# A change to a kernel

A Trainium2 kernel in Tile. Each change is traced through the code before it is run; then its result is given, and at the end why.

## The inputs

From the reference program:

~~~python
kernel_name = 'mk_recurrent_d2_jaxref_r8_9585d6'
~~~

The reference program's inputs, by name, type and shape:

~~~text
L0_attn_x: float32 [4, 512, 128]
L0_attn_Wq: float32 [128, 1024]
L0_attn_Wk: float32 [128, 1024]
L0_attn_Wv: float32 [128, 1024]
L0_attn_Wo: float32 [1024, 128]
L0_attn_betas: float32 [1, 16, 1, 64]
L0_attn_memory0: float32 [1, 16, 64, 64]
L0_attn_z0: float32 [1, 16, 1, 64]
L0_ffn_Wr: float32 [128, 8]
L0_ffn_Wg: float32 [8, 128, 64]
L0_ffn_Wu: float32 [8, 128, 64]
L0_ffn_Wd: float32 [8, 64, 128]
L0_ffn_Sg: float32 [128, 128]
L0_ffn_Su: float32 [128, 128]
L0_ffn_Sd: float32 [128, 128]
L0_ffn_expert_bias: float32 [8]
L1_attn_Wq: float32 [128, 128]
L1_attn_bq: float32 [128]
L1_attn_Wk: float32 [128, 128]
L1_attn_bk: float32 [128]
L1_attn_Wv: float32 [128, 128]
L1_attn_bv: float32 [128]
L1_attn_Wo: float32 [128, 128]
L1_attn_bo: float32 [128]
L1_attn_phase_modulators: float32 [16, 16]
L1_attn_interference_weights: float32 [16]
L1_ffn_wg1: float32 [128, 32]
L1_ffn_bg1: float32 [32]
L1_ffn_wg2: float32 [32, 8]
L1_ffn_w_in: float32 [8, 128, 256]
L1_ffn_w_out: float32 [8, 256, 128]
~~~

## The kernel

This version passes the check below. Parts that the changes do not touch are left out, as marked.

~~~python
import math
from contextlib import ExitStack
from types import SimpleNamespace
import numpy as np
import concourse.bass as bass
import concourse.tile as tile
from concourse import bass_isa, mybir
from concourse.masks import make_identity
from concourse._compat import with_exitstack
F32 = mybir.dt.float32
I32 = mybir.dt.int32
BF16 = mybir.dt.bfloat16
# ... lines 13 to 16 left out
PSUM = bass.MemoryType.PSUM
P = 128
B, S, D = 4, 512, 128
# ... lines 20 to 60 left out
class Kernel:
# ... lines 62 to 244 left out
        half, t = (pool.tile([P, n], F32, name=f"{w}{name}") for w in ("half", "newt"))
# ... lines 246 to 252 left out
        for _ in range(3):
# ... lines 254 to 256 left out
    def norm_scale(self, mv, rstd, tiles, root=True):
# ... lines 258 to 279 left out
        bufs = 4 if self.four else 3
# ... lines 281 to 291 left out
        for at in range(0, 96, 32):
# ... lines 293 to 380 left out
                at = pool.tile([P, 4, 2, NE], F32, name=name("at", b), tag="at", bufs=2)
# ... lines 382 to 470 left out
    def attn0(self, xnT, g0, stack, between):
# ... lines 472 to 618 left out
        def attend(n):
# ... lines 620 to 631 left out
            both = pool.tile([P, 2, 2, 4], F32, name=f"rd{n}", tag="rd")
            sums = both[:, 0]
            self.vec1(nc.vector.tensor_scalar_max(sums, heads(ps)[:, :, :, DK], SUM_MIN / 2))
            t = pool.tile([P, 4, 2, DK], F32, name=f"t2{n}", tag="t2")
            divided(ps, over(t), both[:, 1], sums)
            self.vec1(nc.vector.tensor_tensor(self.sums0, both, self.sums0, ALU.max))
# ... lines 638 to 729 left out
    def begin_ffn1(self, pool, psum, layer, rooms=False):
# ... lines 731 to 736 left out
        xnT, acc, xn, hid, out = {}, {}, {}, {}, {}
# ... lines 738 to 745 left out
            before = pool.tile([P, P], BF16, name="before")
# ... lines 747 to 831 left out
            at = pool.tile([P, 4, 2, NE], F32, name=name("at", b), tag="at", bufs=2)
# ... lines 833 to 853 left out
        def down(b, e):
            h, eo = out[b, e], narrow("eo", b, e)
            if e == 0:
                acc[b] = self.of_batch("g", layer, b)
# ... lines 858 to 863 left out
            for k in range(4):
                w = gw[:, b * 4 + k, e : e + 1]
                if e == 0:
                    self.vec1(v.tensor_scalar_mul(acc[b][:, k, :], eo[:, k, :], w))
                else:
                    self.vec1(v.scalar_tensor_tensor(
                        acc[b][:, k, :], eo[:, k, :], w, acc[b][:, k, :], ALU.mult, ALU.add
# ... lines 871 to 936 left out
        def fetch(b, at, n=1):
            if at == 0:
                acc[b] = self.of_batch("g", layer, b)
                got[b] = acc[b], (
# ... lines 941 to 949 left out
        def joined(b, part):
# ... lines 951 to 954 left out
            else:
                self.vec1(v.tensor_add(acc[b], *got[b]))
# ... lines 957 to 959 left out
        )}, xnT=xnT, acc=acc)
    def ffn1(self, first, between, begun=False):
        late = None
        steps = [(b, e) for b in range(B) for e in range(NE)]
        if begun:
# ... lines 965 to 967 left out
        for at, (b, e) in enumerate(steps):
            up, down = (first.up2, first.down2) if begun and b else (first.up, first.down)
            if not begun or 0 < at < len(steps) - 1:
# ... lines 971 to 979 left out
    def gate1(self, pool, acc, name):
        t = pool.tile([P, 4, D], F32, name=f"th{name}", tag="pr1", bufs=2)
        self.act1(t, acc, AF.Tanh, scale=0.5)
        self.pool1(self.nc.gpsimd.tensor_scalar(t, t, 0.5, 0.5, ALU.mult, ALU.add))
        self.pool1(self.nc.gpsimd.tensor_mul(acc, acc, t))
# ... lines 985 to 1002 left out
        of = {}
# ... lines 1004 to 1022 left out
        one, n3 = place[:, 0:1], SCALE1**3
# ... lines 1024 to 1038 left out
        of = self.heads1(pool, keep)
# ... lines 1040 to 1046 left out
        row = pool.tile([n, 1], F32, name="row")
# ... lines 1048 to 1085 left out
        ps = psum.tile([P, 2, WL * H1], F32, name="ownp", tag="t")
# ... lines 1087 to 1348 left out
        at = VALUES + (k * H1 + h) * STRIP - 9 * slot
# ... lines 1350 to 1356 left out
        src, row, full = now["table"], 4 * S, 8 * S
# ... lines 1358 to 1374 left out
        two = slice(2 * half, 2 * half + 2)
# ... lines 1376 to 1378 left out
        v, two = self.nc.vector, slice(2 * half, 2 * half + 2)
# ... lines 1380 to 1388 left out
    def bank1(self, b, mm):
        now, psum = self.now1[b], self.a1p
        def pe():
            out = [
                psum.tile([P, S], F32, name=f"b1_{b}_{mm}_{o}", tag="mix", bufs=2)
# ... lines 1394 to 1410 left out
    def sums1(self, b, mm):
        psum = self.a1p
        def pe():
            ps = psum.tile([P, S], F32, name=f"den{b}_{mm}", tag="mix", bufs=2)
# ... lines 1415 to 1423 left out
        def rest(ps):
            t = self.inv1[b, mm] = self.a1.tile([P, S], F32, name=f"inv{b}_{mm}", tag="inv", bufs=1)
            def inverse(half):
                self.vec1(self.nc.vector.reciprocal(t[:, half], ps[:, half]))
            if b == B - 1:
                return inverse(slice(0, S))
            inverse(slice(0, S // 2))
            return lambda: inverse(slice(S // 2, S))
        return pe, rest
    def quotients1(self, b, mm, x):
        psum = self.a1p
        def pe():
            out = []
            for o in range(2):
                ps = psum.tile([P, S], F32, name=f"mix{b}_{mm}_{x}_{o}", tag="mix", bufs=2)
                rows = slice(o * 64, o * 64 + 64)
                self.mm1(
                    ps, lhsT=self.to_mix[rows, x, mm].rearrange("p q r -> p (q r)"),
                    rhs=self.inv1[b, mm][rows], start=True, stop=True,
                )
                out.append(ps)
            return out
        def rest(out):
            for o in range(2):
                m = 2 * mm + o
                t = self.a1.tile([P, S], F32, name=f"pr{b}_{m}_{x}", tag=f"pr{x}", bufs=4 - 2 * x)
                self.vec1(self.nc.vector.tensor_mul(t, self.banks1[b, m, x], out[o]))
                if x == 0:
                    self.prod1[b, m] = t
                else:
                    self.pool1(
                        self.nc.gpsimd.tensor_add(self.prod1[b, m], self.prod1[b, m], t)
                    )
        return pe, rest
    def output1(self, b, g1):
        nc, psum = self.nc, self.a1p
        def pe():
            po = psum.tile([P, 4, D], F32, name=f"po1_{b}", tag="mix", bufs=2)
            for k in range(4):
                for m in range(4):
                    self.mm1(
                        po[:, k, :], lhsT=self.prod1[b, m][:, k * P : (k + 1) * P],
                        rhs=self.wo_rep[:, m], start=(m == 0), stop=(m == 3),
                    )
            return po
        def rest(po):
            y = self.a1.tile([P, 4, D], F32, name=f"y{b}", tag="pr1", bufs=2)
            self.vec1(nc.vector.tensor_tensor(y, po, bc(self.b1["o"], 1, 4), ALU.add))
            self.pool1(nc.gpsimd.tensor_mul(y, y, g1[b]))
            self.pool1(nc.gpsimd.tensor_add(y, y, self.x[:, b * 4 : b * 4 + 4, :]))
            for k in range(4):
                self.dma1(self.tiles_of(self.out, b * 4 + k), y[:, k])
        return pe, rest
    def large1(self, flag):
        nc, pool, bounds, nb = self.nc, self.a1, self.bounds, 2 * B * H1
        v = nc.vector
        every = pool.tile([P, nb + 2], F32, name="every", bufs=1)
        def first():
            self.vec1(v.tensor_reduce(bounds[:, nb : nb + 1], self.sums0[:, 0], AX.XY, ALU.max))
            self.vec1(v.tensor_reduce(
                bounds[:, nb + 1 : nb + 2], self.sums0[:, 1], AX.XY, ALU.max
            ))
            self.pool1(nc.gpsimd.partition_all_reduce(every, bounds, P, bass_isa.ReduceOp.max))
        def second():
            big = pool.tile([P, B * H1], F32, name="big", bufs=1)
            self.vec1(v.tensor_mul(big, every[:, 0 : B * H1], every[:, B * H1 : nb]))
            most = pool.tile([P, 1], F32, name="most")
            self.vec1(v.tensor_reduce(most, big, AX.X, ALU.max))
            large = pool.tile([P, 1], F32, name="large")
            self.vec1(v.tensor_reduce(large, every[:, 0 : B * H1], AX.X, ALU.max))
            bad = pool.tile([P, 4], F32, name="bad")
            for k, (value, limit) in enumerate((
                (most, (LIMIT / SCALE1) ** 2), (every[:, nb : nb + 1], SUM_MAX),
                (every[:, nb + 1 : nb + 2], 1.0 / SUM_MIN), (large, BIG),
            )):
                self.vec1(v.tensor_scalar(bad[:, k : k + 1], value, limit, None, ALU.is_gt))
            self.vec1(v.tensor_reduce(most, bad, AX.X, ALU.max))
            self.vec1(v.tensor_copy(flag, most))
        return first, second
    def end1(self, b, g1):
        nc, pool, psum = self.nc, self.a1, self.a1p
        v = nc.vector
        y = pool.tile([P, 4, D], F32, name="ye", tag="pr1", bufs=2)
        x = self.x[:, b * 4 : b * 4 + 4, :]
        self.pool1(nc.gpsimd.tensor_mul(y, g1[b], bc(self.b1["o"], 1, 4)))
        self.pool1(nc.gpsimd.tensor_add(y, y, x))
# ... lines 1510 to 1516 stand in the diff
            for k in range(4):
                self.mm1(
                    out[k // 2][:, k % 2, 0:D], lhsT=self.prod1[b, m][:, cols(k)],
                    rhs=self.wo_rep[:, m], start=(m == 0), stop=False,
                )
        def sums(j):
            for x in range(2):
                for half in range(2):
                    self.mm1(
                        den[half * 64 : half * 64 + 64, j],
                        lhsT=self.to_den[:, x, 3].rearrange("p q w -> p (q w)"),
                        rhs=self.banks1[b, 3, x][:, cols(2 * half + j)],
                        start=(x == 0), stop=(x == 1),
                    )
        def inverse(j):
# ... lines 1532 to 1538 stand in the diff
            for x in range(2):
                for half in range(2):
                    rows = slice(half * 64, half * 64 + 64)
                    self.mm1(
# ... lines 1543 to 1548 stand in the diff
                        t[:, half, x], self.banks1[b, 3, x][:, cols(2 * half + j)], ps[half][:, x]
                    ))
        def output(k):
            po, t = out[k // 2][:, k % 2, 0:D], prods[k % 2][:, k // 2]
            for x in range(2):
                self.mm1(
                    po, lhsT=t[:, x], rhs=self.wo_rep[:, 3], start=False, stop=(x == 1),
                )
            r = pool.tile([P, D], F32, name=f"re{k}", tag="re", bufs=1)
            self.vec1(v.tensor_mul(r, po, g1[b][:, k]))
            self.vec1(v.tensor_add(y[:, k], r, y[:, k]))
            self.dma1(self.tiles_of(self.out, b * 4 + k), y[:, k])
# ... lines 1561 to 1567 stand in the diff
    def alone(self, b):
        self.alone1 = self.first1[0][:, 0].rearrange("p (m x r) -> p m x r", m=2, x=2)
        for half in range(2):
            for m in range(2):
                for x in range(2):
                    self.dma1(
                        self.alone1[half * 64 : half * 64 + 64, m, x],
                        self.to_mix[m * 64 : m * 64 + 64, x, 1].rearrange("p q r -> p (q r)"),
                    )
    def sums_alone(self, b):
        def pe():
            ps = self.a1p.tile([P, S], F32, name=f"dena{b}", tag="mix", bufs=2)
            for x in range(2):
                for half in range(2):
                    self.mm1(
                        ps[half * 64 : half * 64 + 64, 0 : S // 2],
                        lhsT=self.to_den[:, x, 2].rearrange("p q w -> p (q w)"),
                        rhs=self.banks1[b, 2, x][:, half * S // 2 : (half + 1) * S // 2],
                        start=(x == 0), stop=(x == 1),
                    )
            return ps
        def rest(ps):
            t = self.inv1[b, 2] = self.a1.tile([P, S], F32, name=f"inva{b}", tag="bank0", bufs=3)
            self.vec1(self.nc.vector.reciprocal(t[:, 0 : S // 2], ps[:, 0 : S // 2]))
        return pe, rest
    def quotients_alone(self, b):
        def pe():
            out = [
                self.a1p.tile([P, 2, S // 2], F32, name=f"mixa{b}_{half}", tag="mix", bufs=2)
                for half in range(2)
            ]
            for x in range(2):
                for half in range(2):
                    rows = slice(half * 64, half * 64 + 64)
                    self.mm1(
                        out[half][:, x], lhsT=self.alone1[rows, 0, x],
                        rhs=self.inv1[b, 2][rows, 0 : S // 2], start=True, stop=True,
                    )
            return out
        def rest(out):
            ts = [
                self.a1.tile([P, S], F32, name=f"pra{b}_{x}", tag=f"pr{x}", bufs=4 - 2 * x)
                for x in range(2)
            ]
            for half, ps in enumerate(out):
                at = slice(half * S // 2, (half + 1) * S // 2)
                for x in range(2):
                    self.vec1(self.nc.vector.tensor_mul(
                        ts[x][:, at], self.banks1[b, 2, x][:, at], ps[:, x]
                    ))
                self.pool1(self.nc.gpsimd.tensor_add(ts[0][:, at], ts[0][:, at], ts[1][:, at]))
            self.prod1[b, 2] = ts[0]
        return pe, rest
    def scores1(self, i, psum, tag, bufs):
        b, m, k = i // 16, i // 4 % 4, i % 4
        now = self.now1[b]
        out = [
            psum.tile([P, 2, S], F32, name=f"s{i}_{pair}", tag=tag, bufs=bufs)
            for pair in range(2)
        ]
        for r in range(4):
            rows = slice(r % 2 * HALF, r % 2 * HALF + HALF)
            self.mm1(
                out[r // 2][:, r % 2], lhsT=now["k", m][rows, r // 2, k * P : (k + 1) * P],
                rhs=now["q", m][rows, r // 2], start=True, stop=True,
            )
        return out
    def function1(self, i, f, src, place=None):
        out = []
        for pair in range(2):
            if place is not None:
                t = place[:, 2 * pair : 2 * pair + 2]
            else:
                t = self.a1.tile([P, 2, S], F32, name=f"e{f}_{i}_{pair}", tag=f"e{f}", bufs=4)
            if f == 0:
                self.act1(t, src[pair], AF.Exp, scale=SCALE1 * A)
            elif i and pair and i % 16 in RELIEVED[i // 16 == B - 1]:
                self.vec1(self.nc.vector.tensor_mul(t, src[pair], src[pair]))
            else:
                self.act1(t, src[pair], AF.Square)
# ... lines 1648 to 1655 left out
    def attn1(self, xnT, g1, rest):
# ... lines 1657 to 1660 left out
        ) as self.a1p:
# ... lines 1662 to 1666 left out
            def over_keys(i, f, ex):
                b, m, k = i // 16, i // 4 % 4, i % 4
                if k == 0 and f == 0:
                    accs[b, m] = psum.tile([P, S], F32, name=f"acc{b}_{m}", tag="acc", bufs=2)
# ... lines 1671 to 1718 left out
            for i in range(n):
# ... lines 1720 to 1738 left out
                chunks = [mixing(b, t)] + [
                    x for fb, at in ((b + 1, t), (b + 2, t - 16)) if fb < B
                    for x in self.prepared1(fb, xnT, psum, ("mix", 2)).get(at, [])
# ... lines 1742 to 1974 left out
    def head1(self, pool, psum, name, n, b, h, comb):
        nc = self.nc
        u, rows = h // 4, slice((h % 4) * 32, (h % 4) * 32 + D1)
        ps = psum.tile([P, S], F32, name=f"s{name}", tag="s")
# ... lines 1979 to 1982 left out
        acc = pool.tile([P, S], F32, name=f"acc{name}", tag="acc")
        for w0 in range(0, WL, WC):
# ... lines 1985 to 2005 left out
            for w in range(WC):
                if w0 + w == 0:
                    nc.vector.tensor_scalar_mul(acc, ex[:, w, :], den[:, w : w + 1])
                else:
                    nc.vector.scalar_tensor_tensor(
                        acc, ex[:, w, :], den[:, w : w + 1], acc, ALU.mult, ALU.add
                    )
        pt = psum.tile([P, 4, P], F32, name=f"pt{name}", tag="pt")
        for k in range(4):
            nc.tensor.transpose(pt[:, k, :], acc[:, k * P : (k + 1) * P], self.ident)
# ... lines 2016 to 2025 left out
    def run(self):
# ... lines 2027 to 2121 left out
        for b, at, then in ((2, 20, 33), (3, 28, 50)):
# ... lines 2123 to 2126 left out
        flag = self.attn1(first.xnT, first.acc, rest)
# ... lines 2128 to 2131 left out
    def run_any(self):
        tc = self.tc
        with tc.tile_pool(name="wf1c", bufs=1) as wf1:
# ... lines 2135 to 2142 left out
            ) as psum:
# ... lines 2144 to 2151 left out
                for b in range(B):
                    self.gate1(pool, first.acc[b], f"c{b}")
        with tc.tile_pool(name="keep", bufs=1) as keep:
# ... lines 2155 to 2158 left out
            self.attn1_any(first.acc)
# ... lines 2160 to 2183 left out
~~~

## The check

Each version is built for the chip and then run in the instruction-level simulator with its race detector on. The run must end, and the outputs must be finite and agree with the reference within bounds. A version can fail by a data race, a semaphore race, a deadlock, NaN or inf, wrong values, a read of memory that it has not written, or a refusal by the build. The simulator fills memory that was never written with NaN and refuses most reads of bytes that still belong to an earlier tile. Tile gives a tile its slot at its first write; tiles of one tag take their slots in the order in which the code first writes them, while other ready work may be reordered; a deadlock over slots is found when the kernel is built. The race detector takes semaphore waits and drains, with what follows from them, as order. Queue order serves between TensorE's matmuls and transposes, except in the row-tile case below; on another engine it does not order a compute instruction's write after an earlier compute instruction's read, whatever the distance. It also counts as data races, when nothing orders them, two engines on one PSUM bank and 32-partition quadrant, reads included; two matmuls from different row tiles of one tiling mode into one bank and quadrant; and two Pool instructions in which different Q7 cores both read or both write the same 16 partitions, the cores being counted from each operand's start partition. A wait on an engine's compute instruction covers its earlier compute instructions. Most reads of SBUF or PSUM bytes last written under another tensor's name are refused, padding included.

## Change 1, to the kernel above

~~~diff
--- before.py
+++ after.py
@@ -1510,7 +1510,7 @@
         den = psum.tile([P, 2, P], F32, name="dene", tag="acc", bufs=2)
         inv = pool.tile([P, 2, P], F32, name="inve", tag="inv", bufs=1)
         out = [psum.tile([P, 2, S], F32, name=f"oute{k}", tag="s", bufs=2) for k in range(2)]
-        prods = {}
+        prods, mixed = {}, {}
         def cols(k):
             return slice(k * P, (k + 1) * P)
         def begun(m):
@@ -1532,7 +1532,7 @@
             self.vec1(v.reciprocal(inv[:, j], den[:, j]))
         def mix(j):
             ps = [
-                psum.tile([P, 2, P], F32, name=f"mixe{j}_{half}", tag="mix", bufs=2)
+                psum.tile([P, 2, P], F32, name=f"mixe{j}_{half}", tag=("mix", "acc")[j], bufs=2)
                 for half in range(2)
             ]
             t = prods[j] = pool.tile([P, 2, 2, P], F32, name=f"pre{j}", tag="pr0", bufs=4)
@@ -1543,6 +1543,9 @@
                         ps[half][:, x], lhsT=self.alone1[rows, 1, x], rhs=inv[rows, j],
                         start=True, stop=True,
                     )
+            mixed[j] = ps
+        def multiplied(j):
+            ps, t = mixed[j], prods[j]
             for half in range(2):
                 for x in range(2):
                     self.vec1(v.tensor_mul(
@@ -1561,7 +1564,7 @@
         alone, rest = self.quotients_alone(b)
         for f, k in (
             (begun, 0), (begun, 1), (sums, 0), (sums, 1), (inverse, 0), (lambda _: rest(alone()), 0),
-            (mix, 0), (inverse, 1), (begun, 2), (mix, 1),
+            (inverse, 1), (mix, 0), (multiplied, 0), (mix, 1), (begun, 2), (multiplied, 1),
             (output, 0), (output, 2), (output, 1), (output, 3),
         ):
             f(k)
~~~

### Trace

1. The diff, hunk by hunk, all in `end1`.
- Hunk 1 adds a Python dict `mixed`.
- Hunk 2 moves the PSUM tiles `mixe1_0` and `mixe1_1` ([P, 2, P] fp32) from tag "mix" to tag "acc", `bufs=2`; `mixe0_*` stay on "mix".
- Hunk 3 splits `mix`: matmuls stay, the four `tensor_mul` into `pre{j}` (tag "pr0", 4 slots) go to `multiplied`.
- Hunk 4 reorders: inverse 1, mix 0, multiplied 0, mix 1, begun 2, multiplied 1.

2. PSUM space. `den = psum.tile([P, 2, P], F32, name="dene", tag="acc", bufs=2)` comes from the same pool `psum = self.a1p`, with the same shape. Each `mixe1_*` needs 2·128·4 = 1024 bytes, padded to one bank. The tag keeps 2 slots and the total does not grow.

3. Does "acc" deadlock? Writes in code order: earlier `acc{b}_{m}`, then `dene` in `sums(0)`, `mixe1_0`, `mixe1_1`. The pool of `over_keys` is named `psum`; its binding is left out.
- `dene` holds slot A. Its readers are `v.reciprocal(inv[:, j], den[:, j])` for j = 0, 1; both are now issued before `mix(0)`.
- `mixe1_0` (x=0, half=0) takes slot B once the last `acc` tile there is released. `mixe1_1` (x=0, half=1) takes slot A once `inverse(1)` finishes.
- For its data, `inverse(1)` needs only `sums(1)` and the `inve` tile, which already has its slot from `inverse(0)`. Neither waits on `mix(1)`.
- The readers of the last `acc3_3` are left out. `sums` reads `self.banks1[b, 3, x]`; nothing printed reads an `acc` tile after `end1` begins.
No cycle is seen in the printed lines.

4. Does "mix" deadlock? `alone()` writes `mixa_0`, `mixa_1`; `rest` reads both in four `tensor_mul`. `mixe0_0` and `mixe0_1` follow on their release; `multiplied(0)` reads them. The tag now carries two tiles fewer.

5. "pr0" with 4 slots. `prod1[b,0]`, `prod1[b,1]` and `pra_0` (`prod1[b,2]`) can be live together. `begun(0)` and `begun(1)` read the first two at the start and release them.
- `pre0` is first written in `multiplied(0)`, `pre1` in `multiplied(1)`, in that code order.
- Live at `multiplied(1)`: at most `prod1[b,2]`, `pre0`, `pre1`, three of four.
- `prods[j]` is set in `mix(j)` before `multiplied(j)` and `output` look it up; `mixed[j] = ps` precedes its lookup.

6. Row tiles and banks in `mix(1)`. x=0: half 0 rows 0–63 into `mixe1_0[:, 0]`, half 1 rows 64–127 into `mixe1_1[:, 0]`; x=1 does likewise into `[:, 1]`. The two row tiles write two live tiles, so two banks.
- Slot reuse: `mixe1_1` (row tile 64) follows `dene`, written by `sums` matmuls. The release of `dene` depends on `inverse(1)` on VectorE, which waited for those matmuls, so semaphore waits connect the two writes.
- `begun(2)` now follows `mix(1)` on TensorE and writes `oute*` on tag "s", other banks.
- Each mix matmul has `start=True, stop=True`; stale written-bits from `dene` are cleared, and cleared bits leave the x=0 data in place.

7. Two engines on `dene`. `inverse(1)` is after both `sums` in the code, and TensorE next writes that bank only after release. In `multiplied(1)` only VectorE reads `mixe1_*`, one PSUM input each, after all four matmuls in code order; Tile serializes same-bank pairs of two engines within a tensor.

8. `inve`. `inverse(1)` writes `inv[:, 1]` before `mix(0)` reads `inv[rows, 0]`: disjoint columns, both written under that name before `mix(j)` reads them. At worst `mix(0)` gains a wait.

9. Accumulation in `oute`. `begun(m)` issues k = 0..3 into `out[k // 2][:, k % 2, 0:D]`; [P, 2, 512] fp32 is 4096 bytes, so each k has its own bank. Order per bank: m=0 `start=True`, m=1, m=2, then `output(k)` x=0, 1. `begun(2)` moves one place later but stays ahead of `output(0)`. The matmuls of `mix(1)` that now precede it clear bits only in "acc" banks. `prod1[b, 2]` is set by `rest` earlier.

10. Values. `multiplied(j)` keeps the expression `t[:, half, x] = banks1[b, 3, x][:, cols(2*half + j)] * ps[half][:, x]`. `output(k)` reads `prods[k % 2][:, k // 2]`: k=0 → pre0 half 0, k=2 → pre0 half 1, k=1, 3 → pre1. All reads come after both `multiplied` calls.

11. Forecast. No fault follows from the printed lines. The riskiest new access is the write of `mixe1_1` into the slot of `dene`; it is closed by `(inverse, 1)` standing before `(mix, 1)`, which releases `dene` through a VectorE read. A residual risk is a slot deadlock through unprinted "acc" readers. The version should pass.

Verdict before the run: it passes the check (chance of passing: 88 in 100).

### Result

The version passed the check. It also gave the right result on a Trainium2 chip.

## Why change 1 passed

A near version failed with a data race:

~~~text
PsumBankConflict: PSUM bank conflict (core 0): PE WRITE(mixe1_10011) and the earlier PE WRITE(mixe1_10011) both use PSUM bank 1, partitions 0-31, and nothing orders them: the earlier instruction is PE instruction #5793 and engine PE is only synchronized with PE instructions through #5788. PSUM collision: two Tensor Engine matmuls from different row tiles (stationary operands at SBUF partitions 0 and 64, tiling mode 64x128) write the same PSUM bank quadrant (partitions 0-127 and 0-127) without ordering. The PE array runs different row tiles of one tiling mode concurrently; on trn2 this is NRT error 1004 (PSUM_COLLISION) at 4 or more fp32 columns per matmul and silently wrong sums at 1-2 colum [cut]
~~~

From that version to this one:

~~~diff
--- before.py
+++ after.py
@@ -1532,12 +1532,8 @@
             self.vec1(v.reciprocal(inv[:, j], den[:, j]))
         def mix(j):
-            if j:
-                both = psum.tile([P, 2, 2, P], F32, name=f"mixe{j}", tag="acc", bufs=2)
-                ps = [both[:, half] for half in range(2)]
-            else:
-                ps = [
-                    psum.tile([P, 2, P], F32, name=f"mixe{j}_{half}", tag="mix", bufs=2)
-                    for half in range(2)
-                ]
+            ps = [
+                psum.tile([P, 2, P], F32, name=f"mixe{j}_{half}", tag=("mix", "acc")[j], bufs=2)
+                for half in range(2)
+            ]
             t = prods[j] = pool.tile([P, 2, 2, P], F32, name=f"pre{j}", tag="pr0", bufs=4)
             for x in range(2):
~~~

The exposed place is `mix(1)`, whose PSUM output moved to tag "acc". Its matmuls alternate `rows = slice(half * 64, half * 64 + 64)`, so `lhsT=self.alone1[rows, 1, x]` starts at partition 0 or 64: two row tiles.

The deciding rule is in the message and in the Trainium skill, page "PSUM — Partial Sum Buffer": different row tiles of one tiling mode must not write one bank and quadrant unordered, and the collision was measured on trn2. Between two such writes the check does not accept TensorE queue order.

The near version used one tile, `both = psum.tile([P, 2, 2, P], F32, name=f"mixe{j}", tag="acc", bufs=2)`. It holds 2·2·128·4 = 2048 bytes per partition, exactly one bank, and `both[:, half]` put both row tiles into it on partitions 0-127. The message names two writes to `mixe1_10011` in bank 1, with stationary operands at partitions 0 and 64.

This version allocates `name=f"mixe{j}_{half}"` once per `half`. The two tiles are live together until `multiplied(1)` and take the two slots of "acc", a bank each, as the "mix" pair did in the passing kernel.

One of the two slots must come from `dene`. `(inverse, 1)` stands before `(mix, 1)` and needs nothing from it, so the slot frees, and that VectorE read orders the `sums` matmuls before the new write. The chip run gave the right result.

The trace in hindsight. The forecast was right. Step 6 decided it: "The two row tiles write two live tiles, so two banks", which is the property the near version lost.

Step 3 rested on left-out lines: the binding of `psum` in `over_keys` and the readers of `acc3_3`. Its assignment of slot A to `mixe1_1` and slot B to `mixe1_0` was a guess; no run shows it. Step 5 assumed that the left-out lines hold no further "pr0" tile live at that point.

The build and the run ended, which settles the slot deadlock doubt of steps 3, 5 and 11. Step 11 ranked the reuse of the `dene` slot as riskiest; the near version failed on the bank shared by two row tiles instead.

To carry over. When a change retags, merges or reshapes PSUM tiles written by matmuls whose operands start at different partitions (0 and 64), count the bytes per partition and check that no two row tiles of one tiling mode write one bank and quadrant unordered. When such tiles move to another tag, check that the earlier tile's last reader does not depend on them.
